# A change to a kernel

A Trainium2 kernel in raw Bass. Each change is traced through the code before it is run; then its result is given, and at the end why.

## The inputs

The reference program's inputs, by name, type and shape:

~~~text
x: float32 [3125, 128]
src: int32 [50000]
dst: int32 [50000]
edge_attr_64: float32 [50000, 64]
L0_gnn_Wf1: float32 [320, 128]
L0_gnn_bf1: float32 [128]
L0_gnn_Ws1: float32 [320, 128]
L0_gnn_bs1: float32 [128]
L0_gnn_gamma1: float32 [128]
L0_gnn_beta1: float32 [128]
L0_gnn_rmean1: float32 [128]
L0_gnn_rvar1: float32 [128]
L0_gnn_Wf2: float32 [320, 128]
L0_gnn_bf2: float32 [128]
L0_gnn_Ws2: float32 [320, 128]
L0_gnn_bs2: float32 [128]
L0_gnn_gamma2: float32 [128]
L0_gnn_beta2: float32 [128]
L0_gnn_rmean2: float32 [128]
L0_gnn_rvar2: float32 [128]
~~~

## The kernel

This version passes the check below. Parts that the changes do not touch are left out, as marked.

~~~python
from contextlib import ExitStack
import numpy as np
import concourse.bass as bass
from concourse import mybir
P = 128
F = 128
FE = 64
Z = 2 * F
N_NODES = 3125
CH = -(-N_NODES // P)
NP = CH * P
N_EDGES = 50000
TQ = 4
QE = TQ * P
QUADS = -(-N_EDGES // QE)
FULL = -(-N_EDGES // P)
EP = QUADS * QE
TILES = EP // P
GQ = 2
TG = TQ // GQ
GROUPS = QUADS * GQ
W = 64
SL = 6
ES = 3
IDX_SETS = -(-QUADS // ES)
COLS = IDX_SETS * ES * TQ
LOG_EXP = "natural_log_exp_and_others"
NG = -(-CH // 4)
TP = 5
SQ = 32
TURN_N = CH // TP
LAST = N_NODES // P
BNS = 6
LN_EPS = 1e-5
BN_EPS = 1e-5
CAP = 40.0
ALU = mybir.AluOpType
ACT = mybir.ActivationFunctionType
# ... lines 39 to 41 left out
AX = mybir.AxisListType
RMAX = bass.bass_isa.ReduceOp.max
FORCE_GENERAL = False
def group(g):
    a, b = 4 * g, min(4 * g + 4, CH)
    return range(a, b), slice(a * P, b * P)
def build(nc, x, src_cols, dst_cols, dst_row, dst_first, edge_t, w_node_in, w_edge_in, bias_in, bn_in, out):
    ctx = ExitStack()
    with ctx:
        def sb(name, shape, dt=F32):
            return ctx.enter_context(nc.sbuf_tensor(name, shape, dt))
        def ps(name, shape, dt=F32):
            return ctx.enter_context(nc.psum_tensor(name, shape, dt))
        def sem(name):
            return ctx.enter_context(nc.semaphore(name))
        a_table = nc.dram_tensor("a_table", (NP, Z), F32).ap()
        b_table = nc.dram_tensor("b_table", (NP, Z), F32).ap()
        x_rows = sb("x_rows", [P, CH, F])
        acc = sb("acc", [P, 2, NP])
        node = sb("node", [P, CH * 2 * Z])
        h_rows = node[:, 0:CH * F].rearrange("p (c f) -> p c f", f=F)
        h_t = node[:, CH * 2 * Z - NP:CH * 2 * Z]
        ahead = node[:].rearrange("p (c s z) -> p c s z", s=2, z=Z)
        edges_col = sb("edges_col", [P, CH])
        inv = sb("inv", [P, CH])
# ... lines 67 to 72 left out
        ident = sb("ident", [P, P])
        ones_bf = sb("ones_bf", [P, P], BF16)
# ... lines 75 to 105 left out
        hot = sb("hot", [P, SL, TQ, W])
# ... lines 107 to 109 left out
        def part(half, start, s, t, n):
            return work[:, half, start:start + s * t * n].rearrange("p (s t n) -> p s t n", s=s, t=t)
        gath = part(0, 0, SL, TQ, Z)
        squares = work[:, 0, 0:CH * SQ].rearrange("p (c q) -> p c q", q=SQ)
# ... lines 114 to 123 left out
        ps_t = ps("ps_t", [P, 512])
        turn_bank = [ps_s[0], ps_s[1], ps_t]
# ... lines 126 to 135 left out
        root_ready = sem("root_ready")
        shift_ready = sem("shift_ready")
        h_ready = sem("h_ready")
        h_ready_act = sem("h_ready_act")
        turned = sem("turned")
        h_t_ready = sem("h_t_ready")
        w_ready = sem("w_ready")
        worst_ready = sem("worst_ready")
        worst_spread = sem("worst_spread")
        flag_ready = sem("flag_ready")
        index_ready = sem("index_ready")
        right_ready = sem("right_ready")
        tab_mm = sem("tab_mm")
        a_rows = sem("a_rows")
        b_rows = sem("b_rows")
        a_out = sem("a_out")
        b_out = sem("b_out")
        bn_ready = sem("bn_ready")
        base_ready = sem("base_ready")
        spread_mm = sem("spread_mm")
        h_part_ready = sem("h_part_ready")
        w_scaled = sem("w_scaled")
        ahead_mm = sem("ahead_mm")
        ahead_rows = sem("ahead_rows")
        edges_mm = sem("edges_mm")
        edges_added = sem("edges_added")
        inv_step = sem("inv_step")
        inv_ready = sem("inv_ready")
        fold_mm = sem("fold_mm")
        edge_in = [sem(f"edge_in{i}") for i in range(ES)]
        dst_in = [sem(f"dst_in{i}") for i in range(ES)]
        win_in = [sem(f"win_in{i}") for i in range(ES)]
        idx_set = sem("idx_set")
# ... lines 169 to 171 left out
        z_ready = sem("z_ready")
# ... lines 173 to 178 left out
        acc_done = sem("acc_done")
# ... lines 180 to 191 left out
        g_hot = sem("g_hot")
        g_sums = sem("g_sums")
        g_acc = sem("g_acc")
        edges_done = sem("edges_done")
        out_ready = sem("out_ready")
        out_sent = sem("out_sent")
        early_edges = ps_t[:, 0:GQ * W].rearrange("p (g w) -> p g w", g=GQ)
        IDX_LOADS, W_LOADS = 3 * 16, 4 * 16
        ACT_GROUPS = 3
        DVE_GROUPS = NG - ACT_GROUPS
        TURNS = QUADS // SL
        REST = QUADS % SL
        def used(u):
            return TURNS + (1 if u < REST else 0)
        def gathered(l, turn, u):
            skipped = TILES - FULL
            return 16 * (TQ * (turn + 1 + l * used(u)) - skipped * (is_last(turn, u) + (l if u == (QUADS - 1) % SL else 0)))
        def loads(l, turn, u, each=1):
            return 16 * each * (turn * (SL // ES) + u // ES + 1 + l * (QUADS // ES + (u % ES < QUADS % ES)))
        def steps(eng, step, ahead, behind):
            lo = 1
            hi = TURNS - 1
            for n in range(-ahead, lo * SL):
                step(n // SL, n % SL)
            with eng.Fori(0, hi - lo) as i:
                for u in range(SL):
                    step(i + lo, u)
            for n in range(hi * SL, QUADS + behind):
                step(n // SL, n % SL)
        def first_then_rest(eng, body, n):
            body(0)
            with eng.Fori(1, n) as i:
                body(i)
        AHEAD = CH - TURNS
        ahead_bank = [ps_n, ps_t]
        def ahead_chunk(turn, u, when):
            if u != when or isinstance(turn, int) and not 0 <= turn < TURNS:
                return None
            return turn + AHEAD
        def live(turn, u, shift=0):
            return not isinstance(turn, int) or 0 <= SL * turn + u + shift < QUADS
        def is_last(turn, u):
            return isinstance(turn, int) and SL * turn + u == QUADS - 1
        def at(turn, u, shift):
            m = u + shift
            return (turn + m // SL if m // SL else turn), m % SL
        def first_row(eng, g):
            return eng.value_load(first_i[0:1, bass.ds(g, 1)], min_val=0, max_val=NP - W)
        def targets(eng, turn, u):
            eng.dma_start(dst_b[:, u % ES, :], dst_row[None, bass.ds((turn * SL + u) * QE, QE)].to_broadcast((W, QE)))\
                .then_inc(dst_in[u % ES], 16)
        def choose(eng, fast, general):
            f = eng.value_load(flag[0:1, 0:1], min_val=0, max_val=1)
            with eng.If(f == 0):
                fast()
            with eng.Else():
                general()
        block = ctx.enter_context(nc.Block())
        @block.sync
        def _(sp):
# ... lines 252 to 263 left out
            def edges(turn, u):
                sp.dma_start(left[W:P, u % ES, :], edge_t[:, bass.ds((turn * SL + u) * QE, QE)])\
                    .then_inc(edge_in[u % ES], 16)
            def first_edges():
                for u in range(ES):
                    targets(sp, 0, u)
                    edges(0, u)
            def nothing():
                pass
            first_edges()
            for l in range(2):
                def load(turn, u):
                    if not live(turn, u):
                        return
                    n = turn * SL + u
                    if live(turn, u, -ES):
                        sp.wait_ge(z_mm, n + l * QUADS - ES + 1)
                        edges(turn, u)
                    rows = [first_row(sp, n * GQ + k) for k in range(GQ)]
                    if not live(turn, u, -1):
                        sp.wait_ge(a_out, 16 * (l + 1) * TURN_N)
                    for k in range(GQ):
                        sp.dma_start(right[0:W, u % ES, k, :], a_table[bass.ds(rows[k], W), :])\
                            .then_inc(win_in[u % ES], 16)
                def first_edges_again():
                    sp.wait_ge(z_mm, QUADS)
                    first_edges()
                def store(table, rows_ready, stage, sent):
                    for i in range(TURN_N):
                        c = i * TP
                        sp.wait_ge(rows_ready, l * CH + c + TP)
                        sp.dma_start(table[c * P:(c + TP) * P, :].rearrange("(c p) z -> p c z", p=P),
                                     stage[:, c:c + TP, :]).then_inc(sent, 16)
                if l:
                    choose(sp, first_edges_again, nothing)
                store(b_table, b_rows, ahead[:, :, 1, :] if l else b_stage, b_out)
                store(a_table, a_rows, ahead[:, :, 0, :] if l else a_stage, a_out)
                def fast():
                    steps(sp, load, 0, 0)
                def general():
                    if l == 0:
                        sp.wait_ge(edge_in[0], 16)
                    def tile(t):
                        if l or not isinstance(t, int):
                            sp.wait_ge(g_z_mm, t + l * TILES)
                        sp.dma_start(left[W:P, 0, 0:P], edge_t[:, bass.ds(t * P, P)]).then_inc(g_edge_in, 16)
                    first_then_rest(sp, tile, TILES)
                if l == 0:
# ... lines 312 to 314 left out
            for g in range(NG):
                chunks, cols = group(g)
                whole = min(chunks.stop, LAST) - chunks.start
                sp.wait_ge(out_ready, NG + g + 1)
                if whole:
                    sp.dma_start(out[cols.start:cols.start + whole * P, :].rearrange("(c p) f -> p c f", p=P),
# ... lines 321 to 324 left out
        def _(pool):
            nc.gpsimd.memset(ident[:], 0.0).then_inc(iota_ready, 1)
            nc.gpsimd.iota(iota_i[:], pattern=[[1, P]], base=0, channel_multiplier=0).then_inc(iota_ready, 1)
            nc.gpsimd.iota(part_i[:], pattern=[[0, 1]], base=0, channel_multiplier=1).then_inc(iota_ready, 1)
            nc.gpsimd.memset(ones_bf[:], 1.0).then_inc(iota_ready, 1)
            nc.gpsimd.memset(ones_row[:], 1.0).then_inc(iota_ready, 1)
            pool.wait_ge(iota_ready, 5)
            nc.gpsimd.affine_select(out=ident[:], in_=ident[:], compare_op=ALU.not_equal, fill=1.0, base=0,
                                    pattern=[[-1, P]], channel_multiplier=1).then_inc(ident_ready, 1)
            nc.gpsimd.memset(acc[:], 0.0).then_inc(acc_zero, 1)
            pool.wait_ge(w_in, W_LOADS)
            for k, gate_columns in enumerate((w_node[:, :, :, 0, :], w_edge[W:P, :, 0, :], bias[:, :, 0, :])):
                nc.gpsimd.tensor_scalar(gate_columns, gate_columns, -1.0, None, ALU.mult).then_inc(w_ready, 1)
                pool.wait_ge(w_ready, k + 1)
            pool.wait_ge(worst_ready, 1)
            nc.gpsimd.partition_all_reduce(worst_all[:], worst[:], P, RMAX).then_inc(worst_spread, 1)
            pool.wait_ge(idx_in, IDX_LOADS)
            for l in range(2):
                pool.wait_ge(b_out, 16 * (l + 1) * TURN_N)
                def gather(turn, u):
                    if u % ES == ES - 1 and live(turn, u, 1):
                        t2, v = at(turn, u, 1)
                        for w in range(v, v + ES):
                            if live(t2, w, -SL):
                                pool.wait_ge(gath_in[w], gathered(l, t2 - 1, w))
                        nc.gpsimd.tensor_copy(idx[:, v // ES, :], src_i[:, bass.ds((t2 * SL + v) * TQ, ES * TQ)])\
                            .then_inc(idx_set, 1)
                    if live(turn, u):
                        m = turn * SL + u + l * QUADS
                        if isinstance(turn, int):
                            freed, ready = m - SL + 1, turn * (SL // ES) + u // ES + 1 + l * IDX_SETS
                        else:
                            freed, ready = pool.to_reg(m - SL + 1), pool.to_reg(turn * (SL // ES) + u // ES + 1 + l * IDX_SETS)
                        pool.wait_ge(idx_in, IDX_LOADS)
                        if live(turn, u, -SL):
                            pool.wait_ge(z_ready, freed)
                        if u % ES == 0:
                            pool.wait_ge(idx_set, ready)
                        for k in range(TQ):
                            if isinstance(turn, int) and (SL * turn + u) * TQ + k >= FULL:
                                continue
                            nc.gpsimd.indirect_dma_start(
                                gath[:, u, k, :], None, b_table,
                                bass.IndirectOffsetOnAxis(ap=idx[:, u // ES, u % ES * TQ + k:u % ES * TQ + k + 1],
                                                          axis=0)).then_inc(gath_in[u], 16)
                def fast():
                    steps(pool, gather, 1, 0)
                def general():
                    pool.wait_ge(a_out, 16 * (l + 1) * TURN_N)
                    def indices(t, v):
                        nc.gpsimd.tensor_copy(idx[:, v, 0:1], dst_i[:, bass.ds(t, 1)]).then_inc(g_idx_set, 1)
                        nc.gpsimd.tensor_copy(idx[:, v, 1:2], src_i[:, bass.ds(t, 1)]).then_inc(g_idx_set, 1)
                    if l:
                        pool.wait_ge(g_idx_set, 2 * (TILES + 1))
                    indices(0, 0)
                    before = l * (TILES + 1)
                    def tiles(i):
                        for v in range(2):
                            t = i * 2 + v
                            m = t + l * TILES
                            if l or not isinstance(i, int) or v:
                                pool.wait_ge(g_z, m)
                            pool.wait_ge(g_idx_set, (t + before + 1) * 2)
                            indices(t + 1, 1 - v)
                            for k, table in enumerate((a_table, b_table)):
                                nc.gpsimd.indirect_dma_start(
                                    gath[:, 0, k, :], None, table,
                                    bass.IndirectOffsetOnAxis(ap=idx[:, v, k:k + 1], axis=0)).then_inc(g_rows_in, 16)
                    first_then_rest(pool, tiles, TILES // 2)
                if l == 0:
                    pool.wait_ge(flag_ready, 1)
                choose(pool, fast, general)
                if l == 0:
                    pool.wait_ge(inv_ready, 2)
                    nc.gpsimd.memset(acc[:, 1, :], 0.0).then_inc(acc_zero, 1)
        @block.tensor
        def _(pe):
            def transpose(g, part_of):
                for k, c in enumerate(group(g)[0]):
                    t = nc.tensor.transpose(turn_bank[g % 3][:, k * P:(k + 1) * P], part_of(c), ident[:])
                t.then_inc(turned, 1)
            pe.wait_ge(ident_ready, 1)
            for g in range(NG):
                if g < DVE_GROUPS:
                    pe.wait_ge(h_ready, g + 1)
                else:
                    pe.wait_ge(h_ready_act, g - DVE_GROUPS + 1)
                if g >= 3:
                    pe.wait_ge(h_t_ready, g - 2)
                transpose(g, lambda c: h_rows[:, c, :])
            pe.wait_ge(w_ready, 3)
            pe.wait_ge(iota_ready, 5)
            def fold(l):
                for g in range(NG):
                    if g >= 3 or l:
                        pe.wait_ge(out_ready, l * NG + g - 2)
                    for k, c in enumerate(group(g)[0]):
                        mm = nc.tensor.matmul(turn_bank[g % 3][:, k * P:(k + 1) * P], acc[:, l, c * P:(c + 1) * P],
                                              scales[:, l, :], start=True, stop=True)
                    mm.then_inc(fold_mm, 1)
            def ahead_product(c, slot):
                pe.wait_ge(h_part_ready, c + 1)
                to = ahead_bank[slot]
                nc.tensor.matmul(to[:, 0:2 * Z], h_part[:, slot, :],
                                 w_node[:, 1].rearrange("p s j f -> p (s j f)"), start=True, stop=False)
                nc.tensor.matmul(to[:, 0:Z], ones_row[:], bias[0:1, 1].rearrange("p j f -> p (j f)"),
                                 start=False, stop=True).then_inc(ahead_mm, 1)
            for l in range(2):
                if l:
                    pe.wait_ge(ahead_rows, CH)
                    pe.wait_ge(w_scaled, 1)
                for c in range(2 * CH):
                    s, c = (1, c) if c < CH else (0, c - CH)
                    if l == 0:
                        pe.wait_ge(h_t_ready, c // 4 + 1)
                    if c >= TP:
                        pe.wait_ge((a_rows, b_rows)[s], l * CH + c - TP + 1)
                    elif s == 0:
                        pe.wait_ge(b_rows, (l + 1) * CH - TP + c + 1)
                    nc.tensor.matmul(bank[c % TP][:, 0:Z], (acc[:, 0] if l else h_t)[:, c * P:(c + 1) * P],
                                     w_node[:, 0, s, :, :].rearrange("p j f -> p (j f)"),
# ... lines 446 to 456 left out
                else:
                    fold(0)
                    pe.wait_ge(out_ready, NG)
                def products(turn, u):
                    if live(turn, u):
                        m = turn * SL + u + l * QUADS
                        pe.wait_ge(hots_ready, m + 1)
                        pe.wait_ge(edge_in[u % ES], loads(l, turn, u))
                        pe.wait_ge(win_in[u % ES], loads(l, turn, u, GQ))
                        if live(turn, u, -2):
                            pe.wait_ge(z_ready, m - 1)
                        for k in range(TQ):
                            mm = nc.tensor.matmul(ps_z[u % 2][:, k, :], left[:, u % ES, k * P:(k + 1) * P],
                                                  right[:, u % ES, k // TG, :], start=True, stop=True)
                        mm.then_inc(z_mm, 1)
                    def count_edges(slot, g, sums):
                        bits = hot[:, slot, :, :].bitcast(BF16).rearrange("p t (w two) -> p t w two", two=2)
                        for k in range(TG):
                            mm = nc.tensor.matmul(sums, ones_bf[:], bits[:, g * TG + k, :, 1],
                                                  start=k == 0, stop=k == TG - 1)
                        return mm
                    if l == 0 and is_last(turn, u):
                        for g in range(GQ):
                            mm = count_edges(u, g, early_edges[:, g, :])
                        mm.then_inc(edges_mm, 1)
                    if live(turn, u, -2):
                        v = (u - 2) % SL
                        m = turn * SL + u - 2 + l * QUADS
                        pe.wait_ge(msg_ready, m + 1)
                        if live(turn, u, -4):
                            pe.wait_ge(acc_done, GQ * (m - 1))
                        sums = ps_s[v % 2][:, 0:GQ * 2 * W].rearrange("p (g s w) -> p g s w", g=GQ, s=2)
                        for g in range(GQ):
                            for k in range(TG):
                                mm = nc.tensor.matmul(sums[:, g, 0, :], msg[:, v % 2, g * TG + k, :],
                                                      hot[:, v, g * TG + k, :], start=k == 0, stop=k == TG - 1)
                            if l == 0 and not is_last(turn, u - 2):
                                mm = count_edges(v, g, sums[:, g, 1, :])
                        mm.then_inc(sums_mm, 1)
                    c = ahead_chunk(turn, u, 2)
                    if l == 0 and c is not None:
                        pe.wait_ge(ahead_rows, c)
                        ahead_product(c, 0)
                def fast():
                    steps(pe, products, 0, 2)
                def general():
                    def tile(t):
                        m = t + l * TILES
                        pe.wait_ge(g_edge_in, 16 * (m + 1))
                        if l or not isinstance(t, int):
                            pe.wait_ge(g_zb, m)
                        nc.tensor.matmul(ps_z[0][:, 0, :], left[W:P, 0, 0:P], right[W:P, 0, 0, :],
                                         start=True, stop=True).then_inc(g_z_mm, 1)
                        with pe.Fori(0, CH) as w:
                            pe.wait_ge(g_msg, m + 1)
                            pe.wait_ge(g_hot, m * CH + w + 1)
                            bits = hot_w[:].bitcast(BF16).rearrange("p (w two) -> p w two", two=2)
                            mm = nc.tensor.matmul(ps_s[0][:, 0:P], msg[:, 0, 0, :], hot_w[:],
                                                  start=True, stop=True)
                            if l == 0:
                                mm = nc.tensor.matmul(ps_s[0][:, P:2 * P], ones_bf[:], bits[:, :, 1],
                                                      start=True, stop=True)
                            mm.then_inc(g_sums, 1)
                    if l == 0:
                        with pe.Fori(AHEAD, CH) as c:
                            pe.wait_ge(ahead_rows, c)
                            ahead_product(c, 0)
                    first_then_rest(pe, tile, TILES)
# ... lines 525 to 531 left out
        def _(act):
            act.wait_ge(var_ready, 1)
            nc.scalar.activation(rstd[:], var[:], ACT.Sqrt).then_inc(root_ready, 1)
            act.wait_ge(var_ready, 2)
            nc.scalar.activation(bn_tmp[:, :, 1], bn_tmp[:, :, 0], ACT.Sqrt).then_inc(root_ready, 1)
            act.preload_act_table_set(LOG_EXP)
            act.wait_ge(shift_ready, 1)
            for g in range(DVE_GROUPS, NG):
                for c in group(g)[0]:
                    a = nc.scalar.activation(h_rows[:, c, :], x_rows[:, c, :], ACT.Relu,
                                             bias=shift[:, c:c + 1], scale=rstd[:, c:c + 1])
                a.then_inc(h_ready_act, 1)
            with act.Fori(0, TURN_N) as i:
                for u in range(TP):
                    act.wait_ge(tab_mm, i * TP + u + 1)
                    nc.scalar.copy(b_stage[:, bass.ds(i * TP + u, 1), :], bank[u][:, 0:Z].unsqueeze(1))\
                        .then_inc(b_rows, 1)
            act.wait_ge(bn_ready, 1)
            act.wait_ge(tab_mm, 2 * CH)
            nc.scalar.activation(w_node[:, 0], w_node[:, 1], ACT.Identity, scale=bn_scale[:, 0:1]).then_inc(w_scaled, 1)
            def ahead_part(c, slot):
                nc.scalar.activation(h_part[:, slot, :], h_t[:, bass.ds(c * P, P)], ACT.Identity,
                                     bias=bn_shift[:, 0:1]).then_inc(h_part_ready, 1)
            def ahead_copy(c, slot):
                act.wait_ge(ahead_mm, c + 1)
                nc.scalar.copy(node[:, bass.ds(c * 2 * Z, 2 * Z)], ahead_bank[slot][:, 0:2 * Z])\
                    .then_inc(ahead_rows, 1)
            act.wait_ge(base_ready, 1)
            for c in range(AHEAD + 1):
                if c < AHEAD:
                    if c >= 2:
                        act.wait_ge(ahead_mm, c - 1)
                    ahead_part(c, c % 2)
                if c:
# ... lines 566 to 594 left out
                def fast():
                    steps(act, logs, 1, 0)
                def general():
                    def tile(t):
                        m = t + l * TILES
                        act.wait_ge(g_z, m + 1)
                        nc.scalar.activation(lnz[:, 0, 0], z[:, 0, 0], ACT.Exp).then_inc(g_exp, 1)
                        act.wait_ge(g_exp, m + 1)
                        nc.scalar.activation(lnz[:, 0, 0], lnz[:, 0, 0], ACT.Ln, bias=1.0).then_inc(g_ln, 1)
                        act.wait_ge(g_ln, m + 1)
                        nc.scalar.activation(gate[:, 0, 0], lnz[:, 0, 0, 0:F], ACT.Exp, scale=-1.0)\
                            .then_inc(g_gate, 1)
                    if l == 0:
                        with act.Fori(AHEAD, CH) as c:
                            act.wait_ge(ahead_mm, c)
                            ahead_part(c, 0)
                            ahead_copy(c, 0)
                    first_then_rest(act, tile, TILES)
# ... lines 613 to 616 left out
        def _(dve):
            done = [0]
            def link(ins):
                done[0] += 1
                ins.then_inc(prep, 1)
                dve.wait_ge(prep, done[0])
# ... lines 623 to 633 left out
            link(nc.vector.scalar_tensor_tensor(var[:], tmp[:], F / 4.0, var[:], ALU.mult, ALU.add))
            nc.vector.tensor_scalar(var[:], var[:], 1.0 / F, LN_EPS, ALU.mult, ALU.add).then_inc(var_ready, 1)
            dve.wait_ge(w_in, W_LOADS)
            nc.vector.tensor_scalar(bn_tmp[:, :, 0], bn[:, :, 3], BN_EPS, None, ALU.add).then_inc(var_ready, 1)
            dve.wait_ge(root_ready, 1)
            link(nc.vector.reciprocal(rstd[:], rstd[:]))
            nc.vector.scalar_tensor_tensor(shift[:], mean[:], -1.0, rstd[:], ALU.mult, ALU.mult)\
                .then_inc(shift_ready, 1)
            for g in range(NG + 2):
                if g < DVE_GROUPS:
                    for c in group(g)[0]:
                        nrm = nc.vector.tensor_scalar(h_rows[:, c, :], x_rows[:, c, :], mean[:, c:c + 1],
                                                      rstd[:, c:c + 1], ALU.subtract, ALU.mult)
                    nrm.then_inc(h_ready, 1)
                if g >= 2:
                    dve.wait_ge(turned, g - 1)
                    cols = group(g - 2)[1]
                    nc.vector.tensor_scalar(h_t[:, cols], turn_bank[(g - 2) % 3][:, 0:cols.stop - cols.start],
                                            0.0, None, ALU.max).then_inc(h_t_ready, 1)
            dve.wait_ge(root_ready, 2)
            link(nc.vector.reciprocal(bn_tmp[:, :, 1], bn_tmp[:, :, 1]))
# ... lines 655 to 682 left out
            def fold(l):
                for g in range(NG):
                    dve.wait_ge(fold_mm, l * NG + g + 1)
                    for k, c in enumerate(group(g)[0]):
                        add = nc.vector.scalar_tensor_tensor(
                            x_rows[:, c, :], turn_bank[g % 3][:, k * P:(k + 1) * P], inv[:, c:c + 1], x_rows[:, c, :],
                            ALU.mult, ALU.add)
                    add.then_inc(out_ready, 1)
            def edge_weights(l):
                for j in range(ES):
                    mv = nc.vector.tensor_copy(
                        right[W:P, j], w_edge[W:P, l].rearrange("p j f -> p (j f)").unsqueeze(1)
                        .to_broadcast((FE, GQ, Z)))
                mv.then_inc(right_ready, 1)
            dve.wait_ge(w_ready, 3)
            edge_weights(0)
            for l in range(2):
                if l == 0:
                    with dve.Fori(0, TURN_N) as i:
                        for u in range(TP):
                            dve.wait_ge(tab_mm, CH + i * TP + u + 1)
                            nc.vector.tensor_tensor(a_stage[:, bass.ds(i * TP + u, 1), :],
                                                    bank[u][:, 0:Z].unsqueeze(1),
                                                    bias[:, l].rearrange("p j f -> p (j f)").unsqueeze(1),
                                                    ALU.add).then_inc(a_rows, 1)
                    dve.wait_ge(spread_mm, 1)
                    dve.wait_ge(base_ready, 1)
                    nc.vector.tensor_tensor(x_rows[:], x_rows[:],
                                            ps_s[0][:, 0:P].unsqueeze(1).to_broadcast((P, CH, F)), ALU.add)\
                        .then_inc(base_ready, 1)
                else:
                    dve.wait_ge(ahead_rows, CH)
                    def rows_of(s, rows_ready):
                        with dve.Fori(0, TURN_N) as i:
                            for u in range(TP):
                                c = i * TP + u
                                dve.wait_ge(tab_mm, (3 - s) * CH + c + 1)
                                there = node[:, bass.ds(c * 2 * Z + s * Z, Z)]
                                nc.vector.scalar_tensor_tensor(there, bank[u][:, 0:Z], inv[:, bass.ds(c, 1)], there,
                                                               ALU.mult, ALU.add).then_inc(rows_ready, 1)
                    dve.wait_ge(inv_ready, 2)
                    rows_of(1, b_rows)
                    rows_of(0, a_rows)
                    edge_weights(1)
                    dve.wait_ge(base_ready, 2)
                    fold(0)
                dve.wait_ge(acc_zero, l + 1)
                def elementwise(turn, u):
                    if live(turn, u):
# ... lines 732 to 735 left out
                        if live(turn, u, -2):
                            dve.wait_ge(soft_ready, m - 1)
                        nc.vector.tensor_tensor(z[:, h], ps_z[h][:], gath[:, u], ALU.add).then_inc(z_ready, 1)
                    if live(turn, u, -2):
                        rows = [first_row(dve, (turn * SL + u - 2) * GQ + g) for g in range(GQ)]
                    if live(turn, u, -1):
# ... lines 742 to 746 left out
                        nc.vector.scalar_tensor_tensor(soft[:, h], lnz[:, h, :, F:Z], CAP, z[:, h, :, F:Z],
                                                       ALU.min, ALU.max).then_inc(soft_ready, 1)
                    if live(turn, u, -1):
                        h = (u - 1) % 2
# ... lines 751 to 757 left out
                    for g in range(GQ):
                        if live(turn, u, -2):
                            h = u % 2
                            m = turn * SL + u - 2 + l * QUADS
                            if g == 0:
                                dve.wait_ge(sums_mm, m + 1)
                            if live(turn, u, -3) or g:
                                dve.wait_ge(acc_done, GQ * m + g)
                            sums = ps_s[h][:, 0:GQ * 2 * W].rearrange("p (g s w) -> p g s w", g=GQ, s=2)
                            k = 1 if l or is_last(turn, u - 2) else 2
                            there = acc[:, l:l + k, bass.ds(rows[g], W)]
                            nc.vector.tensor_tensor(there, there, sums[:, g, 0:k, :], ALU.add).then_inc(acc_done, 1)
                        if live(turn, u, 2):
                            t2, v = at(turn, u, 2)
                            n = t2 * SL + v
                            m = n + l * QUADS
# ... lines 774 to 781 left out
                                                    target[:, bass.ds(n * GQ + g, 1)], None, ALU.is_equal)
                            if g == GQ - 1:
                                nc.vector.tensor_tensor(
                                    hot[:, v], iota_f[:, 0:W].unsqueeze(1).to_broadcast((P, TQ, W)),
                                    rel[:, bass.ds(n * TQ, TQ)].unsqueeze(2).to_broadcast((P, TQ, W)),
                                    ALU.is_equal).then_inc(hots_ready, 1)
                    if l == 0 and is_last(turn, u - 1):
                        rows = [first_row(dve, (QUADS - 1) * GQ + g) for g in range(GQ)]
                        dve.wait_ge(edges_mm, 1)
                        dve.wait_ge(acc_done, GQ * (QUADS - 1))
                        for g in range(GQ):
                            if g:
                                dve.wait_ge(edges_added, g)
                            there = acc[:, 1, bass.ds(rows[g], W)]
                            nc.vector.tensor_tensor(there, there, early_edges[:, g, :], ALU.add)\
                                .then_inc(edges_added, 1)
                        dve.wait_ge(edges_added, GQ)
                        dve.wait_ge(z_ready, QUADS)
                        inverses(0)
                def inverses(half):
                    c0, c1 = ((0, 2 * TP), (2 * TP, CH))[half]
                    for a in range(0, P, SQ):
                        nodes = acc[a:a + SQ, 1, :].rearrange("p (c q) -> p c q", q=P)
                        t = nc.vector.transpose(squares[a:a + SQ, c0:c1, :], nodes[:, c0:c1, a:a + SQ])
                    t.then_inc(inv_step, 1)
                    dve.wait_ge(inv_step, 2 * half + 1)
                    nc.vector.tensor_scalar(edges_col[:, c0:c1], squares[:, c0:c1, 0], 1.0, None, ALU.max)\
                        .then_inc(inv_step, 1)
                    dve.wait_ge(inv_step, 2 * half + 2)
                    nc.vector.reciprocal(inv[:, c0:c1], edges_col[:, c0:c1]).then_inc(inv_ready, 1)
                def fast():
                    steps(dve, elementwise, 2, 2)
                    dve.wait_ge(acc_done, GQ * QUADS * (l + 1))
                    dve.sem_inc(edges_done, 1)
                def general():
                    def tile(t):
                        m = t + l * TILES
                        dve.wait_ge(g_z_mm, m + 1)
                        dve.wait_ge(g_rows_in, 32 * (m + 1))
                        nc.vector.tensor_tensor(z[:, 0, 0], ps_z[0][:, 0], gath[:, 0, 0], ALU.add).then_inc(g_zb, 1)
                        dve.wait_ge(g_zb, m + 1)
                        nc.vector.tensor_tensor(z[:, 0, 0], z[:, 0, 0], gath[:, 0, 1], ALU.add).then_inc(g_z, 1)
                        dve.wait_ge(g_ln, m + 1)
                        nc.vector.scalar_tensor_tensor(soft[:, 0, 0], lnz[:, 0, 0, F:Z], CAP, z[:, 0, 0, F:Z],
                                                       ALU.min, ALU.max).then_inc(g_soft, 1)
                        nc.vector.tensor_copy(rel_w[:], dst_f[:, bass.ds(t, 1)]).then_inc(g_rel, 1)
                        dve.wait_ge(g_gate, m + 1)
                        dve.wait_ge(g_soft, m + 1)
                        if l or not isinstance(t, int):
                            dve.wait_ge(g_acc, m * CH)
                        nc.vector.tensor_tensor(msg[:, 0, 0], gate[:, 0, 0], soft[:, 0, 0],
                                                ALU.mult).then_inc(g_msg, 1)
                        with dve.Fori(0, CH) as w:
                            dve.wait_ge(g_rel, m * (CH + 1) + w + 1)
                            nc.vector.tensor_scalar(hot_w[:], iota_f[:], rel_w[:], None, ALU.is_equal)\
                                .then_inc(g_hot, 1)
                            dve.wait_ge(g_hot, m * CH + w + 1)
                            nc.vector.tensor_scalar(rel_w[:], rel_w[:], -float(P), None, ALU.add).then_inc(g_rel, 1)
                            dve.wait_ge(g_sums, m * CH + w + 1)
                            k = 2 - l
                            there = acc[:, l:l + k, bass.ds(w * P, P)]
                            nc.vector.tensor_tensor(
                                there, there, ps_s[0][:, 0:k * P].rearrange("p (s w) -> p s w", s=k),
                                ALU.add).then_inc(g_acc, 1)
                    first_then_rest(dve, tile, TILES)
                    dve.wait_ge(g_acc, CH * TILES * (l + 1))
                    dve.sem_inc(edges_done, 1)
                    if l == 0:
                        inverses(0)
                if l == 0:
                    dve.wait_ge(flag_ready, 1)
                choose(dve, fast, general)
                if l == 0:
                    inverses(1)
            dve.wait_ge(out_ready, NG)
            fold(1)
_WEIGHTS = [f"{n}{l}" for l in (1, 2) for n in ("Wf", "bf", "Ws", "bs", "gamma", "beta", "rmean", "rvar")]
def kernel(**inputs):
    import concourse.bacc as bacc
    from concourse.bass_utils import run_bass_kernel_spmd
# ... lines 862 to 869 left out
    cols = np.zeros((2, P, COLS), np.int32)
# ... lines 871 to 889 left out
    aps = {n: nc.dram_tensor(f"in_{n}", a.shape, mybir.dt.from_np(a.dtype), kind="ExternalInput").ap()
           for n, a in arrays.items()}
    out = nc.dram_tensor("out", (N_NODES, F), F32, kind="ExternalOutput").ap()
# ... lines 893 to 896 left out
~~~

## The check

Each version is built for the chip and then run in the instruction-level simulator with its race detector on. The run must end, and the outputs must be finite and agree with the reference within bounds. A version can fail by a data race, a semaphore race, a deadlock, NaN or inf, wrong values, a read of memory that it has not written, or a refusal by the build. The simulator fills memory that was never written with NaN and refuses most reads of bytes that still belong to an earlier tile.

## Change 1, to the kernel above

~~~diff
--- before.py
+++ after.py
@@ -139,6 +139,7 @@
         h_ready_act = sem("h_ready_act")
         turned = sem("turned")
         h_t_ready = sem("h_t_ready")
+        h_t_ready_act = sem("h_t_ready_act")
         w_ready = sem("w_ready")
         worst_ready = sem("worst_ready")
         worst_spread = sem("worst_spread")
@@ -157,9 +158,6 @@
         w_scaled = sem("w_scaled")
         ahead_mm = sem("ahead_mm")
         ahead_rows = sem("ahead_rows")
-        edges_mm = sem("edges_mm")
-        edges_added = sem("edges_added")
-        inv_step = sem("inv_step")
         inv_ready = sem("inv_ready")
         fold_mm = sem("fold_mm")
         edge_in = [sem(f"edge_in{i}") for i in range(ES)]
@@ -195,7 +193,7 @@
         edges_done = sem("edges_done")
         out_ready = sem("out_ready")
         out_sent = sem("out_sent")
-        early_edges = ps_t[:, 0:GQ * W].rearrange("p (g w) -> p g w", g=GQ)
+        STORES = [(a, a + TP) for a in range(0, CH - TP, TP)] + [(CH - TP, CH - 2), (CH - 2, CH)]
         IDX_LOADS, W_LOADS = 3 * 16, 4 * 16
         ACT_GROUPS = 3
         DVE_GROUPS = NG - ACT_GROUPS
@@ -204,8 +202,9 @@
         def used(u):
             return TURNS + (1 if u < REST else 0)
         def gathered(l, turn, u):
-            skipped = TILES - FULL
-            return 16 * (TQ * (turn + 1 + l * used(u)) - skipped * (is_last(turn, u) + (l if u == (QUADS - 1) % SL else 0)))
+            last = isinstance(turn, int) and SL * turn + u == QUADS - 1
+            passed = l if u == (QUADS - 1) % SL else 0
+            return 16 * (TQ * (turn + 1 + l * used(u)) - (TILES - FULL) * (last + passed))
         def loads(l, turn, u, each=1):
             return 16 * each * (turn * (SL // ES) + u // ES + 1 + l * (QUADS // ES + (u % ES < QUADS % ES)))
         def steps(eng, step, ahead, behind):
@@ -230,8 +229,6 @@
             return turn + AHEAD
         def live(turn, u, shift=0):
             return not isinstance(turn, int) or 0 <= SL * turn + u + shift < QUADS
-        def is_last(turn, u):
-            return isinstance(turn, int) and SL * turn + u == QUADS - 1
         def at(turn, u, shift):
             m = u + shift
             return (turn + m // SL if m // SL else turn), m % SL
@@ -281,7 +278,7 @@
                         edges(turn, u)
                     rows = [first_row(sp, n * GQ + k) for k in range(GQ)]
                     if not live(turn, u, -1):
-                        sp.wait_ge(a_out, 16 * (l + 1) * TURN_N)
+                        sp.wait_ge(a_out, 16 * (l + 1) * len(STORES))
                     for k in range(GQ):
                         sp.dma_start(right[0:W, u % ES, k, :], a_table[bass.ds(rows[k], W), :])\
                             .then_inc(win_in[u % ES], 16)
@@ -289,13 +286,10 @@
                     sp.wait_ge(z_mm, QUADS)
                     first_edges()
                 def store(table, rows_ready, stage, sent):
-                    for i in range(TURN_N):
-                        c = i * TP
-                        sp.wait_ge(rows_ready, l * CH + c + TP)
-                        sp.dma_start(table[c * P:(c + TP) * P, :].rearrange("(c p) z -> p c z", p=P),
-                                     stage[:, c:c + TP, :]).then_inc(sent, 16)
-                if l:
-                    choose(sp, first_edges_again, nothing)
+                    for a, b in STORES:
+                        sp.wait_ge(rows_ready, l * CH + b)
+                        sp.dma_start(table[a * P:b * P, :].rearrange("(c p) z -> p c z", p=P),
+                                     stage[:, a:b, :]).then_inc(sent, 16)
                 store(b_table, b_rows, ahead[:, :, 1, :] if l else b_stage, b_out)
                 store(a_table, a_rows, ahead[:, :, 0, :] if l else a_stage, a_out)
                 def fast():
@@ -340,7 +334,7 @@
             nc.gpsimd.partition_all_reduce(worst_all[:], worst[:], P, RMAX).then_inc(worst_spread, 1)
             pool.wait_ge(idx_in, IDX_LOADS)
             for l in range(2):
-                pool.wait_ge(b_out, 16 * (l + 1) * TURN_N)
+                pool.wait_ge(b_out, 16 * (l + 1) * len(STORES))
                 def gather(turn, u):
                     if u % ES == ES - 1 and live(turn, u, 1):
                         t2, v = at(turn, u, 1)
@@ -370,7 +364,7 @@
                 def fast():
                     steps(pool, gather, 1, 0)
                 def general():
-                    pool.wait_ge(a_out, 16 * (l + 1) * TURN_N)
+                    pool.wait_ge(a_out, 16 * (l + 1) * len(STORES))
                     def indices(t, v):
                         nc.gpsimd.tensor_copy(idx[:, v, 0:1], dst_i[:, bass.ds(t, 1)]).then_inc(g_idx_set, 1)
                         nc.gpsimd.tensor_copy(idx[:, v, 1:2], src_i[:, bass.ds(t, 1)]).then_inc(g_idx_set, 1)
@@ -395,14 +389,15 @@
                     pool.wait_ge(flag_ready, 1)
                 choose(pool, fast, general)
                 if l == 0:
-                    pool.wait_ge(inv_ready, 2)
+                    pool.wait_ge(inv_ready, 1)
                     nc.gpsimd.memset(acc[:, 1, :], 0.0).then_inc(acc_zero, 1)
         @block.tensor
         def _(pe):
-            def transpose(g, part_of):
-                for k, c in enumerate(group(g)[0]):
-                    t = nc.tensor.transpose(turn_bank[g % 3][:, k * P:(k + 1) * P], part_of(c), ident[:])
-                t.then_inc(turned, 1)
+            def copied_out(g):
+                if g < DVE_GROUPS:
+                    pe.wait_ge(h_t_ready, g + 1)
+                else:
+                    pe.wait_ge(h_t_ready_act, g - DVE_GROUPS + 1)
             pe.wait_ge(ident_ready, 1)
             for g in range(NG):
                 if g < DVE_GROUPS:
@@ -410,8 +405,10 @@
                 else:
                     pe.wait_ge(h_ready_act, g - DVE_GROUPS + 1)
                 if g >= 3:
-                    pe.wait_ge(h_t_ready, g - 2)
-                transpose(g, lambda c: h_rows[:, c, :])
+                    copied_out(g - 3)
+                for k, c in enumerate(group(g)[0]):
+                    t = nc.tensor.transpose(turn_bank[g % 3][:, k * P:(k + 1) * P], h_rows[:, c, :], ident[:])
+                t.then_inc(turned, 1)
             pe.wait_ge(w_ready, 3)
             pe.wait_ge(iota_ready, 5)
             def fold(l):
@@ -436,7 +433,7 @@
                 for c in range(2 * CH):
                     s, c = (1, c) if c < CH else (0, c - CH)
                     if l == 0:
-                        pe.wait_ge(h_t_ready, c // 4 + 1)
+                        copied_out(c // 4)
                     if c >= TP:
                         pe.wait_ge((a_rows, b_rows)[s], l * CH + c - TP + 1)
                     elif s == 0:
@@ -469,16 +466,6 @@
                             mm = nc.tensor.matmul(ps_z[u % 2][:, k, :], left[:, u % ES, k * P:(k + 1) * P],
                                                   right[:, u % ES, k // TG, :], start=True, stop=True)
                         mm.then_inc(z_mm, 1)
-                    def count_edges(slot, g, sums):
-                        bits = hot[:, slot, :, :].bitcast(BF16).rearrange("p t (w two) -> p t w two", two=2)
-                        for k in range(TG):
-                            mm = nc.tensor.matmul(sums, ones_bf[:], bits[:, g * TG + k, :, 1],
-                                                  start=k == 0, stop=k == TG - 1)
-                        return mm
-                    if l == 0 and is_last(turn, u):
-                        for g in range(GQ):
-                            mm = count_edges(u, g, early_edges[:, g, :])
-                        mm.then_inc(edges_mm, 1)
                     if live(turn, u, -2):
                         v = (u - 2) % SL
                         m = turn * SL + u - 2 + l * QUADS
@@ -486,12 +473,15 @@
                         if live(turn, u, -4):
                             pe.wait_ge(acc_done, GQ * (m - 1))
                         sums = ps_s[v % 2][:, 0:GQ * 2 * W].rearrange("p (g s w) -> p g s w", g=GQ, s=2)
+                        bits = hot[:, v, :, :].bitcast(BF16).rearrange("p t (w two) -> p t w two", two=2)
                         for g in range(GQ):
                             for k in range(TG):
                                 mm = nc.tensor.matmul(sums[:, g, 0, :], msg[:, v % 2, g * TG + k, :],
                                                       hot[:, v, g * TG + k, :], start=k == 0, stop=k == TG - 1)
-                            if l == 0 and not is_last(turn, u - 2):
-                                mm = count_edges(v, g, sums[:, g, 1, :])
+                            if l == 0:
+                                for k in range(TG):
+                                    mm = nc.tensor.matmul(sums[:, g, 1, :], ones_bf[:], bits[:, g * TG + k, :, 1],
+                                                          start=k == 0, stop=k == TG - 1)
                         mm.then_inc(sums_mm, 1)
                     c = ahead_chunk(turn, u, 2)
                     if l == 0 and c is not None:
@@ -541,6 +531,10 @@
                     a = nc.scalar.activation(h_rows[:, c, :], x_rows[:, c, :], ACT.Relu,
                                              bias=shift[:, c:c + 1], scale=rstd[:, c:c + 1])
                 a.then_inc(h_ready_act, 1)
+            for g in range(DVE_GROUPS, NG):
+                act.wait_ge(turned, g + 1)
+                cols = group(g)[1]
+                nc.scalar.copy(h_t[:, cols], turn_bank[g % 3][:, 0:cols.stop - cols.start]).then_inc(h_t_ready_act, 1)
             with act.Fori(0, TURN_N) as i:
                 for u in range(TP):
                     act.wait_ge(tab_mm, i * TP + u + 1)
@@ -639,7 +633,7 @@
             link(nc.vector.reciprocal(rstd[:], rstd[:]))
             nc.vector.scalar_tensor_tensor(shift[:], mean[:], -1.0, rstd[:], ALU.mult, ALU.mult)\
                 .then_inc(shift_ready, 1)
-            for g in range(NG + 2):
+            for g in range(DVE_GROUPS + 2):
                 if g < DVE_GROUPS:
                     for c in group(g)[0]:
                         nrm = nc.vector.tensor_scalar(h_rows[:, c, :], x_rows[:, c, :], mean[:, c:c + 1],
@@ -712,6 +706,13 @@
                         .then_inc(base_ready, 1)
                 else:
                     dve.wait_ge(ahead_rows, CH)
+                    for a in range(0, P, SQ):
+                        nodes = acc[a:a + SQ, 1, :].rearrange("p (c q) -> p c q", q=P)
+                        turn = nc.vector.transpose(squares[a:a + SQ], nodes[:, :, a:a + SQ])
+                    link(turn)
+                    link(nc.vector.tensor_scalar(edges_col[:], squares[:, :, 0], 1.0, None, ALU.max))
+                    nc.vector.reciprocal(inv[:], edges_col[:]).then_inc(inv_ready, 1)
+                    dve.wait_ge(inv_ready, 1)
                     def rows_of(s, rows_ready):
                         with dve.Fori(0, TURN_N) as i:
                             for u in range(TP):
@@ -720,7 +721,6 @@
                                 there = node[:, bass.ds(c * 2 * Z + s * Z, Z)]
                                 nc.vector.scalar_tensor_tensor(there, bank[u][:, 0:Z], inv[:, bass.ds(c, 1)], there,
                                                                ALU.mult, ALU.add).then_inc(rows_ready, 1)
-                    dve.wait_ge(inv_ready, 2)
                     rows_of(1, b_rows)
                     rows_of(0, a_rows)
                     edge_weights(1)
@@ -764,7 +764,7 @@
                             if live(turn, u, -3) or g:
                                 dve.wait_ge(acc_done, GQ * m + g)
                             sums = ps_s[h][:, 0:GQ * 2 * W].rearrange("p (g s w) -> p g s w", g=GQ, s=2)
-                            k = 1 if l or is_last(turn, u - 2) else 2
+                            k = 2 - l
                             there = acc[:, l:l + k, bass.ds(rows[g], W)]
                             nc.vector.tensor_tensor(there, there, sums[:, g, 0:k, :], ALU.add).then_inc(acc_done, 1)
                         if live(turn, u, 2):
@@ -785,30 +785,6 @@
                                     hot[:, v], iota_f[:, 0:W].unsqueeze(1).to_broadcast((P, TQ, W)),
                                     rel[:, bass.ds(n * TQ, TQ)].unsqueeze(2).to_broadcast((P, TQ, W)),
                                     ALU.is_equal).then_inc(hots_ready, 1)
-                    if l == 0 and is_last(turn, u - 1):
-                        rows = [first_row(dve, (QUADS - 1) * GQ + g) for g in range(GQ)]
-                        dve.wait_ge(edges_mm, 1)
-                        dve.wait_ge(acc_done, GQ * (QUADS - 1))
-                        for g in range(GQ):
-                            if g:
-                                dve.wait_ge(edges_added, g)
-                            there = acc[:, 1, bass.ds(rows[g], W)]
-                            nc.vector.tensor_tensor(there, there, early_edges[:, g, :], ALU.add)\
-                                .then_inc(edges_added, 1)
-                        dve.wait_ge(edges_added, GQ)
-                        dve.wait_ge(z_ready, QUADS)
-                        inverses(0)
-                def inverses(half):
-                    c0, c1 = ((0, 2 * TP), (2 * TP, CH))[half]
-                    for a in range(0, P, SQ):
-                        nodes = acc[a:a + SQ, 1, :].rearrange("p (c q) -> p c q", q=P)
-                        t = nc.vector.transpose(squares[a:a + SQ, c0:c1, :], nodes[:, c0:c1, a:a + SQ])
-                    t.then_inc(inv_step, 1)
-                    dve.wait_ge(inv_step, 2 * half + 1)
-                    nc.vector.tensor_scalar(edges_col[:, c0:c1], squares[:, c0:c1, 0], 1.0, None, ALU.max)\
-                        .then_inc(inv_step, 1)
-                    dve.wait_ge(inv_step, 2 * half + 2)
-                    nc.vector.reciprocal(inv[:, c0:c1], edges_col[:, c0:c1]).then_inc(inv_ready, 1)
                 def fast():
                     steps(dve, elementwise, 2, 2)
                     dve.wait_ge(acc_done, GQ * QUADS * (l + 1))
@@ -846,13 +822,9 @@
                     first_then_rest(dve, tile, TILES)
                     dve.wait_ge(g_acc, CH * TILES * (l + 1))
                     dve.sem_inc(edges_done, 1)
-                    if l == 0:
-                        inverses(0)
                 if l == 0:
                     dve.wait_ge(flag_ready, 1)
                 choose(dve, fast, general)
-                if l == 0:
-                    inverses(1)
             dve.wait_ge(out_ready, NG)
             fold(1)
 _WEIGHTS = [f"{n}{l}" for l in (1, 2) for n in ("Wf", "bf", "Ws", "bs", "gamma", "beta", "rmean", "rvar")]
~~~

### Trace

1. The hunks in order.
- New semaphore `h_t_ready_act`.
- `edges_mm`, `edges_added`, `inv_step` go; `early_edges` on `ps_t` goes.
- `STORES` replaces `TURN_N` equal table stores.
- `gathered` is rewritten and `is_last` removed.
- sync: the `a_out` target uses `len(STORES)`; `if l: choose(sp, first_edges_again, nothing)` is removed; `store` loops over `STORES`.
- gpsimd: `b_out` and `a_out` targets follow; `inv_ready` target goes 2 to 1.
- tensor: `copied_out(g)` replaces direct `h_t_ready` waits; the early edge count of the last quad goes, and every quad counts into `sums[:, g, 1, :]`.
- scalar: copies `h_t` groups from `DVE_GROUPS` up, incrementing `h_t_ready_act`.
- vector: `h_t` loop shortened to `DVE_GROUPS + 2`; `inverses` is replaced by one inline block at l = 1; `k = 2 - l`.

2. Constants: CH = 25, NP = 3200, QUADS = ceil(50000/512) = 98, NG = 7, DVE_GROUPS = 4, TP = 5, SL = 6, ES = 3, TURNS = 16, REST = 2, TILES = 392, FULL = 391.

3. Turning `h_t`. The vector loop runs g = 0..5 and copies groups 0..3 with `turned` targets 1..4. The scalar engine copies 4, 5, 6 with targets 5, 6, 7. The tensor engine before group 3 waits `copied_out(0)`, before 6 `copied_out(3)`, that is `h_t_ready >= 4`; group 6 reuses bank 0 only after group 3 was copied out. Does the plain copy lose the Relu? Groups 4..6 were written by `ACT.Relu` already, so no. Is there a cycle? Scalar increments `h_ready_act` three times before waiting on `turned`, and group 4 needs `copied_out(1)` from vector. None.

4. Operands of that copy: PSUM source, SBUF destination, fp32, scalar engine, which the Trainium skill's PSUM page allows for reading. `h_t` is columns 9600..12800 of `node`, `h_rows` columns 0..3200, so they do not overlap. Tensor's table matmuls wait `copied_out(c // 4)`: c = 0 waits `h_t_ready >= 1`, c = 16 waits `h_t_ready_act >= 1`, c = 24 waits 3. `ahead_part` reads `h_t` after `tab_mm >= 50`, which follows all copies. Ordered.

5. `STORES` = (0,5), (5,10), (10,15), (15,20), (20,23), (23,25): 25 chunks, six entries. `rows_ready` targets reach l*25 + 25, all reachable. Completion is 96 for l = 0 and 192 for l = 1, matching `16 * (l + 1) * len(STORES)` in the printed waits on sync and gpsimd. The slices cover every row once.

6. `gathered`: `last` and `passed` restate the removed expression; for quad 97, turn 16, u = 1, one DMA is skipped. `(98 - 1) % 6 = 1`. Same value as before. Any printed use of `is_last` left? Tensor and vector uses are all in removed lines.

7. Edge counts. Each quad at l = 0 writes `sums[:, g, 1, :]` with its own `start=k == 0`, and vector adds `k = 2` halves into `acc[:, 0:2]`. Groups of one bank run one after another on the tensor queue, each finished before the next starts, so a clearing start hurts no open group. Removed waits on `edges_mm` and `edges_added` go with their increments.

8. Inverses. At l = 1 vector has already passed `acc_done >= 196` in `fast` (or the `g_acc` wait in `general`), so `acc[:, 1]` is complete. `squares` overlays `gath`, slot data of l = 0 already consumed by the z additions; new gathers wait for `b_out >= 192`, which follows `b_rows`, which follows `rows_of`, after this block. The chain transpose, `link`, max, `link`, reciprocal, `inv_ready >= 1` is waited at each step. Pool's `memset(acc[:, 1, :])` waits `inv_ready >= 1`, after the reads; vector waits `acc_zero >= 2` before using the memory again. Closed; `inv_ready` now gets exactly one increment, as its waits expect.

9. The removed `choose(sp, first_edges_again, nothing)`. Who now loads edges and targets for quads 0, 1, 2 of layer 1? `first_edges()` is called once, before `for l in range(2)`. In `load`, `edges(turn, u)` sits under `if live(turn, u, -ES)`; for turn 0, u = 0, 1, 2 the test is 0 <= u - 3, false. So `load` never issues them. `first_edges_again` and `nothing` stay defined, with no printed caller. Lines 312 to 314 are left out and unchanged; a call there in the earlier version would have loaded the quads twice against the same counts, so they cannot be the replacement.

10. The counts for slot 0. Layer 0 loads quads 0, 3, ..., 96: 33 transfers, `edge_in[0]` = 528. In layer 1 `products(0, 0)` runs `pe.wait_ge(edge_in[u % ES], loads(l, turn, u))` with `loads(1, 0, 0)` = 16 * (0 + 0 + 1 + 32 + 1) = 544. The next transfer on slot 0 is quad 3 of layer 1, `edges(0, 3)`, after `sp.wait_ge(z_mm, n + l * QUADS - ES + 1)` = 3 + 98 - 3 + 1 = 99. But `z_mm` is 98 after layer 0, and its 99th increment comes from `products(0, 0)` of layer 1, which is waiting for 544.

11. Can any other increment bring `edge_in[0]` to 544? `edges` is local to the sync block; its printed calls are `first_edges` and `load`. Sync issues in program order, so loads of quads 4, 5 come later and use slots 1, 2 anyway. Sync waits on `z_mm`, tensor waits on `edge_in[0]` or earlier on `hots_ready`: a closed cycle. `dst_in` loses its three `targets` increments too; its waits lie in left-out lines of `elementwise`, so vector may stop first, with the same outcome. The general path uses `g_edge_in` and had `nothing`, so only the fast path is hit.

12. Does a race precede it? Layer 1's first window loads into `right[0:W]` wait `a_out >= 192`, which follows vector's layer 0 work and so the last layer 0 products. `edge_weights(1)` comes after the same. The table stores read stages behind `rows_ready`. No printed access before layer 1 is unordered.

13. Weighing: the copies, stores, counts and inverses hold. The missing reload of three quads is met on every schedule of the fast path in layer 1: `edge_in[0]` stands at 528 against 544 while `z_mm` stands at 98 against 99. The forecast is a deadlock.

Verdict before the run: it deadlocks (chance of passing: 4 in 100).

### Result

The version deadlocked.

~~~text
DeadlockException: Deadlock detected!
simulate(): machine quiescent with 11 timeline(s) still parked — deadlock:
  Core 0: DVE waits for ACT, ACT waits for DVE.
  The program has branches, so an instruction said to be still to come may never run.
  Core 0: DVE is stuck at I-6352 (TensorScalarPtr, kernel.py:781): dst_in0 (Sem144) is 528 and must be >= 544. ACT I-4330 (DMACopy, kernel.py:238) would add 16, but ACT is stuck at it; 5 more instructions would add to it.
  Core 0: ACT is stuck at I-4330 (DMACopy, kernel.py:238): hots_ready (Sem157) is 98 and must be >= 99. DVE I-6354 (TensorTensor, kernel.py:784) would add 1, but comes 2 instructions after I-6352, where DVE is stuck; 19 more instructions would add to it.
  Core 0: PL is stuck at I-2213 (EventSemaphore, just before kernel.py:360): z_ready (Sem159) is 98 and must be >= 99. DVE I-6361 (TensorTensor, kernel.py:738) would add 1, but comes 7 instructions after I-6352, where DVE is stuck; 19 more instructions would add to it.
  Core 0: SP is stuck at I-963 (DMACopy, kernel
~~~

## Trying a fix

Steps 9 to 11 found it: with `choose(sp, first_edges_again, nothing)` gone, layer 1 lacks three quads. The message shows DVE first, at `dst_in0` 528 against 544, and is cut within SP. The call must return before the stores, where `z_mm >= QUADS` frees the slots.

~~~diff
--- before.py
+++ after.py
@@ -291,4 +291,6 @@
                         sp.dma_start(table[a * P:b * P, :].rearrange("(c p) z -> p c z", p=P),
                                      stage[:, a:b, :]).then_inc(sent, 16)
+                if l:
+                    choose(sp, first_edges_again, nothing)
                 store(b_table, b_rows, ahead[:, :, 1, :] if l else b_stage, b_out)
                 store(a_table, a_rows, ahead[:, :, 0, :] if l else a_stage, a_out)
~~~

`first_edges` adds 16 to each `dst_in` and `edge_in` slot, so slot 0 reaches 544 and the cycle through `hots_ready` and `z_mm` opens. The wait for 98 products orders the overwrites after layer 0's reads, and those products need nothing sync issues later. The six table stores, the scalar copies and the single inverse block stay. The remaining risk is a fault in layer 1 that the deadlock hid, or a left-out count; the printed orders look closed. Chance of passing: 90 in 100.

The patched version passed the check.

The run confirms the cause and the restored call, in the simulator only; it was not run on a chip. The patch cures the fault and gives up only the deletion of that call. "must return before the stores" is too strong: by the printed code, `store` waits only on row counts that need no layer 1 edges, so a place after the stores and before the `fast` steps should also do; no run tested it.

## Why change 1 failed

A wait whose count spans both layers needs the first loads of each layer, and `load` skips them for quads 0, 1 and 2 because `live(turn, u, -ES)` is false there. Before the change, `choose(sp, first_edges_again, nothing)` supplied them on the fast path, behind `z_mm >= QUADS`. A chip would hang too on the fast path, because the other increments come too late. The message shows that ACT's next load would bring `dst_in0` to 544, but it waits for `hots_ready` at 99, which DVE adds only after it has passed `dst_in0` at 544. The next printed load for `edge_in[0]` waits for `z_mm` at 99. The wait on `dst_in` and ACT's call of `targets` stand in left-out lines, so that half rests on the message. The hang on a chip was not run.

The trace in hindsight. The forecast was right; steps 9 and 10 decided it. The numbers 544, 99, 192, 196 and 9600 recount as written.

One detail is false. Step 10 says `products(0, 0)` "is waiting for 544"; its first wait is `pe.wait_ge(hots_ready, m + 1)` = 99, and the message has `hots_ready` at 98, so tensor cannot get past that wait. Step 11 already allowed "or earlier on `hots_ready`" and said that vector may stop first on `dst_in`, as the message shows.

Step 9 reasons about left-out lines 312 to 314; the result bears out that they hold no replacement. The trace named no second fault, and the patched version, which keeps the copies, stores and inverse block, supports that.

To carry over. When a change deletes a call that refills buffers between layers, recount for the next layer's first use every semaphore those loads increment, and check which remaining call issues the first slots that a steady-state condition such as `live(turn, u, -ES)` skips.
